# A change to a kernel

A Trainium2 kernel in raw Bass. Each change is traced through the code before it is run; then its result is given, and at the end why.

## The inputs

From the reference program:

~~~python
kernel_name = 'mk_seq_preln_d4_jaxref_r8_2510c3'
~~~

The reference program's inputs, by name, type and shape:

~~~text
L0_attn_hidden_states: float32 [8, 512, 128]
L0_attn_Wq: float32 [128, 128]
L0_attn_Wk: float32 [128, 128]
L0_attn_Wv: float32 [128, 128]
L0_attn_Wo: float32 [128, 128]
L0_ffn_Wv: float32 [128, 128]
L0_ffn_bv: float32 [128]
L0_ffn_Wg: float32 [8, 128]
L0_ffn_bg: float32 [8]
L0_ffn_Wp: float32 [8, 8, 128]
L0_ffn_alpha: float32 []
L0_ffn_g_r: float32 [8]
L0_ffn_b_r: float32 [8]
L0_ffn_g_c: float32 [8]
L0_ffn_b_c: float32 [8]
L0_ffn_W1: float32 [8, 32, 128]
L0_ffn_b1: float32 [8, 32]
L0_ffn_W2: float32 [8, 128, 32]
L0_ffn_b2: float32 [8, 128]
L1_attn_Wq: float32 [128, 128]
L1_attn_Wk: float32 [128, 128]
L1_attn_Wv: float32 [128, 128]
L1_attn_Wo: float32 [128, 128]
L1_attn_bo: float32 [128]
L1_attn_Wf: float32 [8, 64]
L1_attn_bf: float32 [64]
L1_ffn_router_w: float32 [16, 128]
L1_ffn_gate_up_proj: float32 [16, 128, 256]
L1_ffn_down_proj: float32 [16, 128, 128]
L1_ffn_shared_gate_w: float32 [512, 128]
L1_ffn_shared_up_w: float32 [512, 128]
L1_ffn_shared_down_w: float32 [128, 512]
L2_attn_WQ: float32 [128, 128]
L2_attn_WK: float32 [128, 128]
L2_attn_WV: float32 [128, 128]
L2_ffn_expert_sel: float32 [32, 128]
L2_ffn_keys: float32 [32, 128, 64]
L2_ffn_values: float32 [32, 64, 128]
L3_attn_norm1_w: float32 [128]
L3_attn_norm2_w: float32 [128]
L3_attn_dw_kernel: float32 [128, 1, 4]
L3_attn_dw_bias: float32 [128]
L3_attn_pw_w: float32 [128, 128]
L3_attn_pw_b: float32 [128]
L3_attn_x_proj_w: float32 [104, 8]
L3_attn_dt_proj_w: float32 [8, 8]
L3_attn_dt_proj_b: float32 [8]
L3_attn_A_log: float32 [16, 48]
L3_attn_out_proj_w: float32 [128, 128]
L3_attn_out_proj_b: float32 [128]
L3_attn_gate_w: float32 [256, 128]
L3_attn_up_w: float32 [256, 128]
L3_attn_down_w: float32 [128, 256]
L3_ffn_W_fc: float32 [512, 128]
L3_ffn_W_proj: float32 [128, 512]
~~~

## The kernel

This version passes the check below. Parts that the changes do not touch are left out, as marked.

~~~python
import numpy as np
import concourse.bass as bass
from concourse import mybir
from contextlib import ExitStack
NL = 8
D, T, NT = 128, 512, 4
BIGNEG = -1.7014118346046923e38
class Op:
    def __init__(self, eng, fn, waits, cost):
        self.eng, self.fn, self.waits, self.cost = eng, fn, waits, cost
        self.used, self.n, self.sem, self.end = False, 0, None, None
class Queues:
    NAMES = ("tensor", "vector", "scalar", "gpsimd", "sync")
    AFTER = dict(tensor=158, vector=92, scalar=116, gpsimd=26, sync=60)
    BEFORE = dict(tensor=72, vector=37, scalar=37, gpsimd=63, sync=70)
    def __init__(self):
        self.q = {e: [] for e in self.NAMES}
        self.free = {e: 0.0 for e in self.NAMES}
        self.into = None
    def put(self, eng, fn, *waits, sem=None, cost=100.0):
        flat = []
        for w in waits:
            flat += [w] if isinstance(w, Op) else [x for x in (w or []) if x is not None]
        for w in flat:
            w.used = True
        op = Op(eng, fn, flat, cost)
        op.sem = sem
        if self.into is None:
            self.place(op)
        else:
            self.into[eng].append(op)
        return op
    def start(self, op):
        t = self.free[op.eng]
        for w in op.waits:
            if w.end is None:
                return None
            t = max(t, w.end + self.BEFORE[op.eng])
        return t
    def place(self, op):
        t = self.start(op)
        self.free[op.eng] = t + (50.0 if op.sem is not None else op.cost)
        op.end = t + op.cost + self.AFTER[op.eng]
        self.q[op.eng].append(op)
    def merge(self, programs, ahead=120):
        held = [{e: [] for e in self.NAMES} for _ in programs]
        alive = [True] * len(programs)
        while True:
            for i, g in enumerate(programs):
                while alive[i] and sum(map(len, held[i].values())) < ahead:
                    self.into = held[i]
                    alive[i] = next(g, self) is not self
                    self.into = None
            best = None
            for i, h in enumerate(held):
                for e, ops in h.items():
                    if ops:
                        t = self.start(ops[0])
                        if t is not None and (best is None or t < best[0]):
                            best = (t, i, e)
            if best is None:
                break
            self.place(held[best[1]][best[2]].pop(0))
        assert not any(ops for h in held for ops in h.values())
    def number(self):
        for ops in self.q.values():
            n = 0
            for op in ops:
                if op.used and op.sem is None:
                    n += 1
                    op.n = n
    def emit(self, eng, name, sems):
        seen = {}
# ... lines 74 to 89 left out
def program(nc, x_d, w_d, out_d, cols, groups):
    f32, bf16, f32r = mybir.dt.float32, mybir.dt.bfloat16, mybir.dt.float32r
    ALU, ACT, AX = mybir.AluOpType, mybir.ActivationFunctionType, mybir.AxisListType.X
    NB = x_d.shape[1] // T
    W = w_d.shape[1]
    Q = Queues()
    ctx = ExitStack()
    with ctx:
        def sb(name, shape, dt=f32):
            return ctx.enter_context(nc.sbuf_tensor(name, shape, dt))
        def sem(name):
            return ctx.enter_context(nc.semaphore(name))
        wt = sb("wt", [128, W])
        sems = {e: sem("s_" + e) for e in Q.q}
        def wv(name):
            a, b = cols[name]
            return wt[:, a:b]
        def width(ap):
            n = 1
            for z in ap.shape[1:]:
                n *= z
            return n
        def pe(fn, *w, cost):
            return Q.put("tensor", fn, *w, cost=cost)
        def dve(fn, *w, n=512):
            return Q.put("vector", fn, *w, cost=62 + 1.05 * n)
        def act(fn, *w, n=512, ptr=0):
            return Q.put("scalar", fn, *w, cost=52 + 0.833 * n + 93 * ptr)
        def pool(fn, *w, cost):
            return Q.put("gpsimd", fn, *w, cost=cost)
        def mm(out, l, r, start, stop, *w, loose=False):
            n = width(r)
            c = max(64, n) / 2.4
            if r.dtype == f32 or (r.dtype == f32r and n < 256):
                c *= 4
            if n < 64:
                c *= 1.3
            return pe(lambda e: e.matmul(out, l, r, start=start, stop=stop, skip_group_check=loose), *w, cost=c)
        def tr(out, i, *w):
            n = i.shape[0]
            return pe(lambda e: e.transpose(out, i, wv("ident")[0:n, 0:n]), *w, cost=n * 0.95)
        def tt(out, a, b, op, *w):
            return dve(lambda e: e.tensor_tensor(out, a, b, op), *w, n=width(out))
        def ptt(out, a, b, op, *w):
            n = width(out)
            return pool(lambda e: e.tensor_tensor(out, a, b, op), *w, cost=160 * n + 300 if op == POW else 170 + 2.06 * n)
        def ts(out, a, s1, op0, s2, op1, *w):
            n = width(out) // 2 + 58 * sum(not isinstance(z, (int, float, type(None))) for z in (s1, s2))
            if op1 is None:
                return dve(lambda e: e.tensor_scalar(out, a, s1, None, op0), *w, n=n)
            return dve(lambda e: e.tensor_scalar(out, a, s1, s2, op0, op1), *w, n=n)
        def cp(out, a, *w):
            return dve(lambda e: e.tensor_copy(out, a), *w, n=width(out))
        def stt(out, a, s, b, op0, op1, *w):
            return dve(lambda e: e.scalar_tensor_tensor(out, a, s, b, op0, op1), *w, n=width(out))
        def red(out, a, op, *w, neg=None):
            return dve(lambda e: e.tensor_reduce(out, a, AX, op, negate=neg), *w, n=width(a))
        def rcp(out, a, *w):
            return dve(lambda e: e.reciprocal(out, a), *w, n=8 * width(out))
        def ac(out, a, f, *w, **kw):
            ptr = sum(not isinstance(z, (int, float)) for z in kw.values())
            return act(lambda e: e.activation(out, a, f, **kw), *w, n=width(out), ptr=ptr)
        MUL, ADD, SUB, MAX, LT, POW = ALU.mult, ALU.add, ALU.subtract, ALU.max, ALU.is_lt, ALU.pow
        COPY, IDN, EXP, TANH, SQR, RELU, LN, ABS = (ACT.Copy, ACT.Identity, ACT.Exp, ACT.Tanh, ACT.Square,
# ... lines 154 to 158 left out
        t_w, t_x = {}, {}
        def load_x(b, *w):
            dst = xt[b % 4]
            return Q.put("sync", lambda e: e.dma_start(dst[:, :], x_d[:, b * T:(b + 1) * T]), *w, sem=s_x[b], cost=2500)
        t_x[0] = load_x(0)
        for g, (a, b) in enumerate(groups):
            t_w[g] = Q.put("sync", lambda e, a=a, b=b: e.dma_start(wt[:, a:b], w_d[:, a:b]), t_w[g - 1] if g else None,
                           sem=s_w[g], cost=2000 + 2.9 * (b - a))
            if g == 0 and NB > 1:
                t_x[1] = load_x(1)
        for i in range(2, min(4, NB)):
            t_x[i] = load_x(i)
        identb = sb("identb", [128, 128], bf16)
        mqb = sb("mqb", [128, 128], bf16)
        half_b1 = sb("half_b1", [128, 2])
        bfb = sb("bfb", [128, 512], bf16)
        e3b = sb("e3b", [128, 1], bf16)
        gb2 = sb("gb2", [128, 4])
        Wc = sb("Wc", [128, 4 * 128])
        cb = sb("cb", [128, 1])
        negA = sb("negA", [128, 6])
        sel8 = sb("sel8", [128, 256], bf16)
        sel32 = sb("sel32", [128, 2048], bf16)
        repr_ = sb("repr", [128, 1024], f32r)
        C = {}
        def bf3(dst1, dst2, dst3, src, r1, r2, *w):
            d = cp(dst1, src, *w)
            d = tt(r1, src, dst1, SUB, d)
            d = cp(dst2, r1, d)
            d = tt(r2, r1, dst2, SUB, d)
            return cp(dst3, r2, d)
        def consts(o):
            C["id"] = cp(identb[:, :], wv("ident"), t_w[0])
            C["mq"] = cp(mqb[:, :], wv("mneg"))
            C["b1"] = ts(half_b1[:, :], wv("b1"), 0.5, MUL, None, None, t_w[1])
            a0 = ac(gb2[:, 0:1], wv("alpha"), EXP, t_w[1], scale=-1.0)
            a1 = ts(gb2[:, 1:2], gb2[:, 0:1], 1.0, ADD, None, None, a0)
            a2 = rcp(gb2[:, 2:3], gb2[:, 1:2], a1)
            ts(wv("gc"), wv("gc"), gb2[:, 2:3], MUL, None, None, a2)
            C["gb"] = ts(wv("bc"), wv("bc"), gb2[:, 2:3], MUL, None, None, a2)
            def select(dst, n, i, *w):
                v = dst.rearrange("p (e f) -> p e f", f=i)
                b = lambda k: wv("ident")[:, k * n:k * n + n].unsqueeze(2).to_broadcast([128, n, i])
                d = tt(v, b(0), b(1), ADD, *w)
                return tt(v, v, b(2), ADD, d)
            C["sel8"] = select(sel8[:, :], 8, 32, t_w[0])
            yield
            r1, r2, p = o.sm[:, 400:464], o.sm[:, 464:528], wv("bfrow")
            q0, q1, q2 = (o.sm[:, 304 + 32 * k:336 + 32 * k].bitcast(bf16) for k in range(3))
            d = bf3(q0, q1, q2, p, r1, r2, t_w[2])
            d = ts(r1, q0, wv("e012")[:, 0:1], MUL, None, None, d)
            d = stt(r1, q1, wv("e012")[:, 1:2], r1, MUL, ADD, d)
            d = stt(r1, q2, wv("e012")[:, 2:3], r1, MUL, ADD, d)
            d = cp(bfb[:, :].rearrange("p (c f) -> p c f", c=8), r1.unsqueeze(1).to_broadcast([128, 8, 64]), d)
            C["bf"] = cp(e3b[:, :], wv("e012")[:, 3:4], d)
            yield
            C["sel32"] = select(sel32[:, :], 32, 64)
            yield
            for d_ in range(8):
                C["rep"] = cp(repr_[:, 128 * d_:128 * d_ + 128].rearrange("p (h j) -> p h j", j=8),
                              wv("ident").rearrange("p (h j) -> p h j", j=8)[:, :, d_:d_ + 1].to_broadcast([128, 16, 8]))
            for k in range(4):
                C["conv"] = ts(Wc[:, 128 * k:128 * k + 128], wv("pwT"), wv("dw")[:, k:k + 1], MUL, None, None, t_w[6])
            m = mm(o.P[3][:, 0:1], wv("pwT"), wv("dwb"), True, True, t_w[6], o.f[3])
            o.f[3] = C["cb"] = tt(cb[:, :], o.P[3][:, 0:1], wv("pwb"), ADD, m)
            c0 = ac(negA[:, :], wv("Alog"), EXP, t_w[6])
            C["A"] = ts(negA[:, :], negA[:, :], -1.0, MUL, None, None, c0)
            yield
        class S:
            pass
        NTILE = 20
        def stream(s):
            o = S()
            o.P = [ctx.enter_context(nc.psum_tensor(f"P{s}{i}", [128, 512], f32)) for i in range(4)]
            o.M = sb(f"M{s}", [128, NTILE * T])
            o.T = [o.M[:, i * T:(i + 1) * T] for i in range(NTILE)]
            o.up = sb(f"up{s}", [128, T + 3])
            o.sm = sb(f"sm{s}", [128, 560])
            o.st = sb(f"st{s}", [128, 40])
            o.i2 = dve(lambda e: e.memset(o.up[:, :], 0.0))
            o.t = None
            o.f = [None] * 4
            return o
        def tiles(o, a, b):
            return o.M[:, a * T:b * T]
        def bcol(ap):
            return ap.to_broadcast([128, 128])
        def v3(ap, a):
            return ap.rearrange("p (a b) -> p a b", a=a)
        def to_tokens(o, x, b, xtok, *w):
            for j in range(4):
                m = tr(o.P[b][:, 128 * j:128 * j + 128], x[:, 128 * j:128 * j + 128], *w, o.f[b])
            o.f[b] = a = ac(xtok[:, :], o.P[b][:, :], COPY, m)
            return a
        def to_features(o, xtok, b, dst, *w, scale=None):
            for j in range(4):
                m = tr(o.P[b][:, 128 * j:128 * j + 128], xtok[:, 128 * j:128 * j + 128], w[j if len(w) == 4 else 0], o.f[b])
            if scale is None:
                o.f[b] = a = ac(dst, o.P[b][:, :], COPY, m)
            else:
                o.f[b] = a = ac(dst, o.P[b][:, :], COPY, m, scale=scale)
            return a
        XT = NTILE - 1
        def norm(o, x, t_in, dst):
            xk, st = o.T[XT], o.st
            a = to_tokens(o, x, 0, xk, t_in)
            b = [dve(lambda e, j=j: e.bn_stats(st[:, 6 * j:6 * j + 6], xk[:, 128 * j:128 * j + 128]), a, n=128)
                 for j in range(4)]
            for j in range(4):
                d = dve(lambda e, j=j: e.bn_aggr(st[:, 24 + 2 * j:26 + 2 * j], st[:, 6 * j:6 * j + 6]), b[j], n=8)
            d = ts(st[:, 32:36], st[:, 24:32].rearrange("p (j c) -> p j c", c=2)[:, :, 1], 1e-5, ADD, None, None, d)
            o.rs = p = ptt(st[:, 36:40], st[:, 32:36], wv("mhalf")[:, 0:4], POW, d)
            d = []
            for j in range(4):
                c = xk[:, 128 * j:128 * j + 128]
                d.append(ts(c, c, st[:, 24 + 2 * j:25 + 2 * j], SUB, st[:, 36 + j:37 + j], MUL, p))
            o.tt = d[3]
            o.t = to_features(o, xk, 1, dst, *d)
            yield
        def rms(o, xk, t_in, dst, gain, of_norm=False):
            st, y = o.st, o.T[XT - 1]
            if of_norm:
# ... lines 281 to 296 left out
            yield
        def topk_left(o, vals, k, mx, rep, fill, t_in):
            for j in range(4):
                m = dve(lambda e, j=j: e.max(mx[:, j, :], vals[:, j, :]), t_in, n=40)
            m = dve(lambda e: e.memset(mx[:, :, k:8], -3.0e38), m, n=32)
            for j in range(4):
                r = dve(lambda e, j=j: e.match_replace(rep[:, j, :], mx[:, j, :], vals[:, j, :], fill), m, n=40)
            return m, r
        def heads_out(o, wo, oA, oB, oq, oT, low, t_last):
            P, f = o.P, o.f
            b2 = [oA, oB]
            for i in range(2):
                f[2 + i] = a = ac(b2[i][0:72, :], P[2 + i][0:72, :], COPY, t_last[i])
                for w in range(4):
                    m = tr(P[i][:, 72 * w:72 * w + 72], b2[i][0:72, 128 * w:128 * w + 128], a, f[i])
                src = P[i][:, 0:288].rearrange("p (w h c) -> p w h c", w=4, c=9)
                rd = o.sm[:, 32 * i:32 * i + 32].rearrange("p (w h) -> p w h", w=4)
                if low is None:
                    d = rcp(rd, src[:, :, :, 8], m)
                else:
                    d = ts(rd, src[:, :, :, 8], low, MAX, None, None, m)
                    d = rcp(rd, rd, d)
                dst = oq[:, :].rearrange("p (w g h c) -> p w g h c", w=4, g=2, c=8)
                f[i] = to = tt(dst[:, :, i], src[:, :, :, 0:8], rd.unsqueeze(3).to_broadcast([128, 4, 8, 8]), MUL, d)
            t = to_features(o, oq, 2, oT[:, :], to)
            return mm(P[3][:, :], wo, oT[:, :], True, True, t, f[3])
        def attn0(o, x, t_in):
            P, f, Tt = o.P, o.f, o.T
            xn, q, oA, oB = Tt[0], Tt[1], Tt[XT], Tt[5]
            vam = tiles(o, 2, 5)[:, 0:1296]
            kTm = tiles(o, 5, 9)
            PTg = [tiles(o, 9, 13), tiles(o, 13, 17)]
            pq = [Tt[17], Tt[18]]
            negm = o.sm[:, 64:128].rearrange("p (w h) -> p w h", w=4)
            tz = pool(lambda e: e.memset(vam, 0.0), t_in, cost=1500)
            blk = vam.rearrange("p (g h c) -> p g h c", g=2, c=81)
            tz = pool(lambda e: e.memset(blk[:, :, :, 8:9], 1.0), tz, cost=200)
            yield from norm(o, x, t_in, xn[:, :])
            m = mm(P[0][:, :], wv("a0q"), xn[:, :], True, True, o.t, f[0])
            f[0] = tq = ac(q[:, :], P[0][:, :], COPY, m, scale=float(8.0 ** -0.5))
            mm(P[1][:, 0:128], wv("a0k"), xn[:, 0:128], True, True, f[1])
            m = mm(P[1][:, 128:256], xn[:, 0:128], wv("a0v"), True, True)
            tv = cp(blk[:, :, :, 0:8], P[1][:, 128:256].rearrange("p (g h c) -> p g h c", g=2, c=8), m, tz)
            f[1] = tk = tt(v3(kTm, 16), P[1][:, 0:128].unsqueeze(1).to_broadcast([128, 16, 128]),
                           wv("hm").unsqueeze(2).to_broadcast([128, 16, 128]), MUL, m)
            yield
            mq4 = mqb[:, :].unsqueeze(1).to_broadcast([128, 4, 128])
            pv = [None, None]
            units = [(g, w) for g in range(4) for w in range(4)]
            sb_ = [0, 1]
            te = {}
            last = [None, None]
            def score(n):
                g, w = units[n]
                b = n % 2
                mm(P[b][:, :], q[:, 128 * w:128 * w + 128], kTm[:, 512 * g:512 * g + 512], True, False, tq, tk, f[b])
                m = mm(v3(P[b][:, :], 4), identb[:, :], mq4, False, True, C["id"], C["mq"])
                nm = negm[:, w, 4 * g:4 * g + 4]
                r = red(nm, v3(P[b][:, :], 4), MAX, m, neg=True)
                p = pq[n % 2]
                for h in range(4):
                    a = ac(p[:, 128 * h:128 * h + 128], P[b][:, 128 * h:128 * h + 128], EXP, r, te.get(n - 2),
                           bias=negm[:, w, 4 * g + h:4 * g + h + 1])
                f[b] = a
                return a
            nxt = score(0)
            yield
            for n, (g, w) in enumerate(units):
                cur = nxt
                if n < 15:
                    nxt = score(n + 1)
                yield
                p = pq[n % 2]
                PT = PTg[g % 2].rearrange("p (h w q) -> p h w q", h=4, w=4)
                tb = 3 if g < 2 else 2
                for h in range(4):
                    m = tr(P[tb][:, 128 * h:128 * h + 128], p[:, 128 * h:128 * h + 128], cur, f[tb])
                te[n] = m
                if n % 2:
                    f[tb] = tp = cp(PT[:, :, w, :], v3(P[tb][:, :], 4), m, pv[g % 2])
                else:
                    f[tb] = tp = ac(PT[:, :, w, :], v3(P[tb][:, :], 4), COPY, m, pv[g % 2])
                tpp = (tp, tprev) if w else (tp,)
                tprev = tp
                yield
# ... lines 382 to 406 left out
            yield
        def silu_times(g, other, th, s, dst, t_g, t_oth, *fr):
            a = ac(th, g, TANH, t_g, *fr, scale=0.5)
            d = stt(s, th, 1.0, g, ADD, MUL, a)
            return d, stt(dst, s, 0.5, other, MUL, MUL, d, t_oth)
        def gates_to_rows(o, g, n, gp, r1, r2, b, dst, t_in):
            z = dve(lambda e: e.memset(gp.bitcast(f32), 0.0), t_in, n=256)
            gv = gp.rearrange("p (j c) -> p j c", j=4)
            d = bf3(gv[:, :, 0:n], gv[:, :, n:2 * n], gv[:, :, 2 * n:3 * n], g, r1, r2, z)
            for j in range(4):
                m = mm(o.P[b][:, 128 * j:128 * j + 128], gv[:, j, :], identb[:, :], True, True, d, o.f[b])
            o.f[b] = a = ac(dst, o.P[b][:, :], COPY, m)
            return a
        def bfw(tile, i=0):
            return tile[:, 256 * i:256 * i + 256].bitcast(bf16)
        def ffn0(o, x, t_in):
            P, f, Tt, sm = o.P, o.f, o.T, o.sm
            xn, VT, rp, p2 = Tt[0], Tt[1], Tt[2], Tt[3]
# ... lines 425 to 484 left out
            for c in range(2):
                m = mm(P[3][:, :], wv("f0w1")[:, 128 * c:128 * c + 128], VT[:, :], True, True, f[3])
                a0 = ac(hb[:, :], P[3][:, :], IDN, m, tg, bias=wv("b1")[:, c:c + 1])
                f[3] = a = ac(th[:, :], P[3][:, :], TANH, a0, C["b1"], scale=0.5, bias=half_b1[:, c:c + 1])
                d = stt(s1[:, :], th[:, :], 1.0, hb[:, :], ADD, MUL, a)
                tg = stt(hg[c][:, :], s1[:, :], 0.5, wb[c][:, :], MUL, MUL, d, tw[c])
                yield
            mm(P[0][:, :], wv("f0b2")[:, 0:128], wb[0][:, :], True, False, f[0], tw[0])
            mm(P[0][:, :], wv("f0b2")[:, 128:256], wb[1][:, :], False, False, tw[1])
            mm(P[0][:, :], wv("f0w2")[:, 0:128], hg[0][:, :], False, False, tg)
            m = mm(P[0][:, :], wv("f0w2")[:, 128:256], hg[1][:, :], False, True)
            d = tt(x, x, VT[:, :], ADD, m, tv)
            f[0] = o.t = tt(x, x, P[0][:, :], ADD, m, d)
            yield
        def attn1(o, x, t_in):
            P, f, Tt = o.P, o.f, o.T
            xn, qT, kT, oA, oB = Tt[0], Tt[1], Tt[2], Tt[3], Tt[4]
            qf = [Tt[5], Tt[6]]
            kf = [tiles(o, 7, 9), tiles(o, 9, 11)]
            va = tiles(o, 11, 13)[:, 0:576].rearrange("p (j h c) -> p j h c", j=4, c=9)
            kvm = tiles(o, 13, 15)[:, 0:576].rearrange("p (c n) -> p c n", c=8)
            ti = pool(lambda e: e.memset(tiles(o, 11, 13)[:, 0:576], 1.0), t_in, cost=800)
            yield from norm(o, x, t_in, xn[:, :])
            m = mm(P[0][:, :], wv("a1k"), xn[:, :], True, True, o.t, f[0], t_w[2])
            f[0] = tk = ac(kT[:, :], P[0][:, :], COPY, m)
            for j in range(4):
                m = mm(P[2][:, 128 * j:128 * j + 128], xn[:, 128 * j:128 * j + 128], wv("a1v"), True, True, f[2])
            f[2] = tv = cp(va[:, :, :, 0:8].rearrange("p j h c -> p (j h) c"),
                           P[2][:, :].rearrange("p (g c) -> p g c", c=8), m, ti)
            m = mm(P[1][:, :], wv("a1q"), xn[:, :], True, True, f[1])
            f[1] = tq = ac(qT[:, :], P[1][:, :], COPY, m)
            yield
            done = [None, None]
            tkf = [None, None]
            def features(j):
                k = kf[j % 2]
                for c in range(2):
                    mm(P[c][:, :], kT[:, 128 * j:128 * j + 128], wv("a1f")[:, 512 * c:512 * c + 512], True, False, tk, f[c])
                    m = mm(P[c][:, :], bcol(e3b[:, 0:1]), bfb[:, :], False, True, C["bf"])
                    f[c] = tkf[j % 2] = ac(k[:, 512 * c:512 * c + 512], P[c][:, :], RELU, m, done[j % 2])
            features(0)
            yield
            for j in range(4):
                if j < 3:
                    features(j + 1)
                yield
                k = kf[j % 2]
                for c in range(8):
                    g = c // 4
                    m = mm(P[2 + g][:, 72 * (c % 4):72 * (c % 4) + 72], k[:, 128 * c:128 * c + 128],
                           va[:, j, 8 * g:8 * g + 8, :].rearrange("p h c -> p (h c)"), j == 0 and c % 4 == 0, j == 3,
                           tkf[j % 2], tv, f[2 + g], loose=True)
                done[j % 2] = m
                yield
            for g in range(2):
                f[2 + g] = tkv = tt(kvm[:, 4 * g:4 * g + 4, :], v3(P[2 + g][:, 0:288], 4), v3(wv("kvmask"), 4), MUL, m)
            yield
            used = [None, None]
            last = [None, None]
            ta = [None] * 8
            def qfeat(c):
                b = c % 2
                m = mm(P[b][:, :], wv("a1f")[:, 128 * c:128 * c + 128], qT[:, :], True, True, tq, f[b])
                f[b] = ta[c] = ac(qf[b][:, :], P[b][:, :], RELU, m, used[b], bias=wv("bf2"))
            qfeat(0)
            for c in range(8):
                if c < 7:
                    qfeat(c + 1)
                g = c // 4
                used[c % 2] = last[g] = mm(P[2 + g][0:72, :], kvm[:, c, :], qf[c % 2][:, :], c % 4 == 0, c % 4 == 3,
                                           ta[c], tkv, f[2 + g])
                yield
            m = heads_out(o, wv("a1o"), oA, oB, qf[0], qf[1], 1e-6, last)
            f[3] = o.t = stt(x, P[3][:, :], wv("a1bo"), x, ADD, ADD, m)
            yield
        def ffn1(o, x, t_in):
            P, f, Tt, sm = o.P, o.f, o.T, o.sm
            xn, xs, xk = Tt[0], Tt[1], Tt[XT]
            th, s1, t1, tm = [Tt[2], Tt[3]], [Tt[4], Tt[5]], [Tt[6], Tt[7]], [Tt[8], Tt[9]]
            mp, mT = bfw(Tt[10], 0), bfw(Tt[10], 1)
            yield from norm(o, x, t_in, xn[:, :])
            tx = o.t
            for j in range(4):
# ... lines 568 to 613 left out
            yield
        def attn2(o, x, t_in):
            P, f, Tt, sm = o.P, o.f, o.T, o.sm
            xn, qT, kT, Vs = Tt[0], Tt[1], Tt[2], Tt[3]
# ... lines 618 to 674 left out
            yield
        def ffn2(o, x, t_in):
            P, f, Tt, sm = o.P, o.f, o.T, o.sm
            xn = Tt[0]
# ... lines 679 to 698 left out
            def up(c):
                i = c % 2
                m = mm(P[2][:, :], wv("f2k")[:, 128 * c:128 * c + 128], xn[:, :], True, True, f[2], tx)
                f[2] = a = ac(rl[i][:, :], P[2][:, :], RELU, m, um[i])
                b = (1, 3)[i]
                m = mm(P[b][:, :], sel32[:, 128 * c:128 * c + 128], gT, True, True, tgT, f[b], C["sel32"])
                f[b] = tr_[i] = tt(hg[i][:, :], rl[i][:, :], P[b][:, :], MUL, m, a, um[i])
# ... lines 706 to 714 left out
            yield
        def attn3(o, x, t_in):
            P, f, Tt, sm = o.P, o.f, o.T, o.sm
            xn, xh = Tt[0], Tt[1]
            dt, du = Tt[2], Tt[3]
            r_ = lambda z: z.bitcast(f32r)
            dr = [o.xr[:, i * T:(i + 1) * T] for i in range(4)]
            Bc = [Tt[4], Tt[5], Tt[6], Tt[7], Tt[18], Tt[19]]
            dub, aa, bb, xg = [Tt[8], Tt[9]], [Tt[10], Tt[11], Tt[12]], [Tt[13], Tt[14], Tt[15]], [Tt[16], Tt[17]]
            up = o.up[:, :]
            yield from norm(o, x, t_in, xn[:, :])
            tx = o.t
            yield from rms(o, Tt[XT], o.tt, up[:, 3:3 + T], wv("n1w"), of_norm=True)
            for k in range(4):
                m = mm(P[0][:, :], Wc[:, 128 * k:128 * k + 128], up[:, k:k + T], k == 0, k == 3, o.t, o.i2, f[0],
                       C["conv"], C["cb"])
            f[0] = th_ = ac(xh[:, :], P[0][:, :], IDN, m, bias=cb[:, 0:1])
            yield
            m = mm(P[1][:, :], wv("dtx"), xh[:, :], True, True, th_, f[1])
            f[1] = a = ac(Tt[10][:, :], P[1][:, :], COPY, m)
            m = mm(P[2][:, :], wv("dtp"), Tt[10][:, :], True, True, a, f[2])
            f[2] = tb = ac(Tt[11][:, :], P[2][:, :], IDN, m, bias=wv("dtb"))
# ... lines 737 to 742 left out
            for c in range(6):
                b = 1 + c % 2
                m = mm(P[b][:, :], wv("WB")[:, 128 * c:128 * c + 128], xh[:, :], True, True, th_, f[b])
                f[b] = tB = ac(Bc[c][:, :], P[b][:, :], COPY, m)
            d = stt(Tt[12][:, :], Tt[13][:, :], -1.0, Tt[12][:, :], ADD, SUB, dw, az)
            d = tt(Tt[12][:, :], Tt[12][:, :], Tt[15][:, :], MUL, d, ae)
            d = tt(Tt[14][:, :], Tt[14][:, :], Tt[12][:, :], SUB, d)
            tdt = stt(dt[:, :], Tt[11][:, :], 0.0, Tt[14][:, :], MAX, ADD, d)
            tdu = tt(du[:, :], dt[:, :], xh[:, :], MUL, tdt, th_)
            d = cp(dr[0], dt[:, :], tdt)
            d1 = tt(dr[1], dt[:, :], dr[0].bitcast(f32), SUB, d)
            d = cp(dr[2], du[:, :], tdu)
            d2 = tt(dr[3], du[:, :], dr[2].bitcast(f32), SUB, d)
            yield
            NR = 3
            sc, hm_, xm = [None] * NR, [None] * NR, [None, None]
            dtr = [Tt[2], Tt[3]]
            udt, udu = [None, None], [None, None]
            tdtr, tdub, txg = [None] * 8, [None] * 8, [None] * 8
            def rep(d_, j):
                R = repr_[:, 128 * d_:128 * d_ + 128]
                mm(P[0][:, :], R, dr[j], True, False, d2 if j else d1, f[0], C["rep"])
                return mm(P[0][:, :], R, dr[j + 1], False, True)
            def rep_dt(d_, m):
                f[0] = tdtr[d_] = ac(dtr[d_ % 2][:, :], P[0][:, :], COPY, m, udt[d_ % 2])
            def rep_du(d_, m):
                f[0] = tdub[d_] = ac(dub[d_ % 2][:, :], P[0][:, :], COPY, m, udu[d_ % 2])
            def out_y(d_):
                xm[d_ % 2] = mm(P[3][:, :], wv("sumd")[:, 8 - d_:136 - d_], xg[d_ % 2][:, :], d_ == 0, d_ == 7, txg[d_], f[3])
                return xm[d_ % 2]
            def gather(n, ts_):
                d_, c = n // 6, n % 6
                i = d_ % 2
                g = 1 + i
                hm_[n % NR] = m = mm(P[g][:, :], wv("WC")[:, 128 * c:128 * c + 128], bb[n % NR][:, :], c == 0, c == 5, ts_, f[g])
                if c == 5:
                    f[g] = m
            def times_x(d_, m):
                f[1 + d_ % 2] = txg[d_] = tt(xg[d_ % 2][:, :], xh[:, :], P[1 + d_ % 2][:, :], MUL, m, xm[d_ % 2])
            rep_dt(0, rep(0, 0))
            rep_du(0, rep(0, 2))
            yield
            ts_ = None
            for n in range(48):
                d_, c = n // 6, n % 6
                i, k = d_ % 2, n % NR
                ta = ac(aa[k][:, :], dtr[i][:, :], EXP, tdtr[d_], sc[k], C["A"], scale=negA[:, c:c + 1])
                if c == 5:
                    tb_ = tt(bb[k][:, :], dub[i][:, :], Bc[c][:, :], MUL, tdub[d_], tB, hm_[k])
                    udt[i], udu[i] = ta, [tb_, tbp]
                else:
                    tbp = tb_ = ptt(bb[k][:, :], dub[i][:, :], Bc[c][:, :], MUL, tdub[d_], tB, hm_[k])
# ... lines 795 to 834 left out
            yield
        def ffn3(o, x, t_in):
            P, f, Tt = o.P, o.f, o.T
            xn, r, n0, n1, tmp, accu = Tt[0], [Tt[1], Tt[2]], Tt[3], [Tt[4], Tt[5]], Tt[6], Tt[7]
# ... lines 839 to 842 left out
            def up(c):
                i = c % 2
                b = 2 + i
                m = mm(P[b][:, :], wv("f3c")[:, 128 * c:128 * c + 128], xn[:, :], True, True, tx, f[b], t_w[7])
                f[b] = a = ac(r[i][:, :], P[b][:, :], RELU, m, um[i])
                tr_[i] = ac(r[i][:, :], r[i][:, :], SQR, a)
# ... lines 849 to 868 left out
        LAYERS = [attn0, ffn0, attn1, ffn1, attn2, ffn2, attn3, ffn3][:NL]
        t_out = []
        def run(s, o):
            if s == 0:
                yield from consts(o)
            for b in todo:
                x = xt[b % 4][:, :]
                t = [t_x[b], o.t]
                for layer in LAYERS:
                    yield from layer(o, x, t)
                    t = o.t
                tout = Q.put("sync", lambda e, x=x, b=b: e.dma_start(out_d[:, b * T:(b + 1) * T], x), t, sem=s_o[b],
                             cost=2500)
                t_out.append(tout)
                if b + 4 < NB:
                    t_x[b + 4] = load_x(b + 4, tout)
                yield
        todo = iter(range(NB))
        streams = [stream(s) for s in range(2)]
        for s, o in enumerate(streams):
            o.xr = sb(f"xr{s}", [128, 4 * T], f32r)
        Q.merge([run(s, streams[s]) for s in range(2)])
        Q.put("sync", lambda e: e.nop(), *t_out)
        Q.number()
        block = ctx.enter_context(nc.Block())
        @block.sync
        def _(e):
            Q.emit(e, "sync", sems)
        @block.tensor
        def _(e):
            Q.emit(e, "tensor", sems)
        @block.vector
        def _(e):
            Q.emit(e, "vector", sems)
        @block.scalar
        def _(e):
            Q.emit(e, "scalar", sems)
        @block.gpsimd
        def _(e):
            Q.emit(e, "gpsimd", sems)
def layout(I):
    f = np.float32
    cols, parts, groups, at = {}, [], [], 0
    def add(name, a):
        nonlocal at
        a = np.asarray(a, f)
        full = np.zeros((128, a.shape[1]), f)
        full[:a.shape[0]] = a
        cols[name] = (at, at + a.shape[1])
        parts.append(full)
        at += a.shape[1]
    def group():
        groups.append((groups[-1][1] if groups else 0, at))
    def lhs(w):
        return np.ascontiguousarray(np.asarray(w).T)
    def rows(v):
        return np.broadcast_to(np.asarray(v).reshape(1, -1), (128, np.asarray(v).size))
    def col(v, n=1):
        return np.tile(np.asarray(v).reshape(-1), n).reshape(-1, 1)
    def bd(blk):
        blk = np.asarray(blk)
        n = blk.shape[1]
        z = np.zeros((128, 16 * n), f)
        for h in range(16):
            z[8 * h:8 * h + 8, n * h:n * h + n] = blk
        return z
    def chunks(w):
        w = np.asarray(w)
        c = w.shape[0] // 128
        return w.reshape(c, 128, w.shape[1]).transpose(1, 0, 2).reshape(128, -1)
    p = np.arange(128)
    eye = np.eye(128, dtype=f)
    add("ident", eye)
    tri = np.where(p[None, :] > p[:, None], f(BIGNEG), f(0))
    add("mneg", tri)
    add("hm", (p[:, None] // 8 == np.arange(16)[None]).astype(f))
    add("mhalf", np.full((128, 8), -0.5, f))
    add("phalf", np.full((128, 32), 0.5, f))
    for n, k in (("a0q", "Wq"), ("a0k", "Wk"), ("a0v", "Wv"), ("a0o", "Wo")):
        add(n, lhs(I["L0_attn_" + k]))
    group()
    add("f0v", lhs(I["L0_ffn_Wv"]))
    add("f0bv", col(I["L0_ffn_bv"]))
    add("f0rp", np.concatenate([lhs(I["L0_ffn_Wg"]), lhs(np.asarray(I["L0_ffn_Wp"]).reshape(64, 128))], 1))
    add("f0bg", rows(I["L0_ffn_bg"]))
    add("gr", rows(I["L0_ffn_g_r"]))
    add("br", rows(I["L0_ffn_b_r"]))
    add("gc", rows(I["L0_ffn_g_c"]))
    add("bc", rows(I["L0_ffn_b_c"]))
    add("alpha", rows(I["L0_ffn_alpha"]))
    add("f0w1", lhs(np.asarray(I["L0_ffn_W1"]).reshape(256, 128)))
    add("b1", np.asarray(I["L0_ffn_b1"]).reshape(2, 128).T)
    add("f0w2", chunks(np.asarray(I["L0_ffn_W2"]).transpose(0, 2, 1).reshape(256, 128)))
    b2 = np.zeros((128, 256), f)
    for e in range(8):
        b2[32 * (e % 4), 128 * (e // 4):128 * (e // 4) + 128] = np.asarray(I["L0_ffn_b2"])[e]
    add("f0b2", b2)
    group()
    for n, k in (("a1q", "Wq"), ("a1k", "Wk"), ("a1v", "Wv"), ("a1o", "Wo")):
        add(n, np.asarray(I["L1_attn_" + k]))
    add("a1bo", col(I["L1_attn_bo"]))
    add("a1f", bd(I["L1_attn_Wf"]))
    add("bf2", col(I["L1_attn_bf"], 2))
    add("bfrow", rows(I["L1_attn_bf"]))
    add("e012", np.concatenate([eye[:, 0:3], eye[:, 0:3].sum(1, keepdims=True, dtype=f)], 1))
    km = np.zeros((128, 4, 72), f)
    for c in range(4):
        km[0:64, c, 18 * c:18 * c + 9] = 1
        km[64:128, c, 18 * c + 9:18 * c + 18] = 1
    add("kvmask", km.reshape(128, -1))
    group()
    add("f1r", lhs(I["L1_ffn_router_w"]))
    add("f1sg", lhs(I["L1_ffn_shared_gate_w"]))
    add("f1su", lhs(I["L1_ffn_shared_up_w"]))
    add("f1sd", chunks(lhs(I["L1_ffn_shared_down_w"])))
    add("f1gu", np.asarray(I["L1_ffn_gate_up_proj"]).transpose(1, 0, 2).reshape(128, -1))
    add("f1d", np.asarray(I["L1_ffn_down_proj"]).transpose(1, 0, 2).reshape(128, -1))
    group()
# ... lines 987 to 1024 left out
def kernel(**inputs):
# ... lines 1026 to 1028 left out
    B = x.shape[0]
# ... lines 1030 to 1033 left out
    x_d = nc.dram_tensor("in_x", xT.shape, f32, kind="ExternalInput").ap()
    w_d = nc.dram_tensor("in_w", w.shape, f32, kind="ExternalInput").ap()
    out_d = nc.dram_tensor("out_0", xT.shape, f32, kind="ExternalOutput").ap()
# ... lines 1037 to 1041 left out
~~~

## The check

Each version is built for the chip and then run in the instruction-level simulator with its race detector on. The run must end, and the outputs must be finite and agree with the reference within bounds. A version can fail by a data race, a semaphore race, a deadlock, NaN or inf, wrong values, a read of memory that it has not written, or a refusal by the build. The simulator fills memory that was never written with NaN and refuses most reads of bytes that still belong to an earlier tile.

## Change 1, to the kernel above

~~~diff
--- before.py
+++ after.py
@@ -171,8 +171,7 @@
         identb = sb("identb", [128, 128], bf16)
         mqb = sb("mqb", [128, 128], bf16)
         half_b1 = sb("half_b1", [128, 2])
-        bfb = sb("bfb", [128, 512], bf16)
-        e3b = sb("e3b", [128, 1], bf16)
+        wfs = sb("wfs", [128, 256], f32r)
         gb2 = sb("gb2", [128, 4])
         Wc = sb("Wc", [128, 4 * 128])
         cb = sb("cb", [128, 1])
@@ -203,14 +202,11 @@
                 return tt(v, v, b(2), ADD, d)
             C["sel8"] = select(sel8[:, :], 8, 32, t_w[0])
             yield
-            r1, r2, p = o.sm[:, 400:464], o.sm[:, 464:528], wv("bfrow")
-            q0, q1, q2 = (o.sm[:, 304 + 32 * k:336 + 32 * k].bitcast(bf16) for k in range(3))
-            d = bf3(q0, q1, q2, p, r1, r2, t_w[2])
-            d = ts(r1, q0, wv("e012")[:, 0:1], MUL, None, None, d)
-            d = stt(r1, q1, wv("e012")[:, 1:2], r1, MUL, ADD, d)
-            d = stt(r1, q2, wv("e012")[:, 2:3], r1, MUL, ADD, d)
-            d = cp(bfb[:, :].rearrange("p (c f) -> p c f", c=8), r1.unsqueeze(1).to_broadcast([128, 8, 64]), d)
-            C["bf"] = cp(e3b[:, :], wv("e012")[:, 3:4], d)
+            lo, hi, raw = o.sm[:, 0:256], o.sm[:, 256:512], wv("a1f")
+            d = cp(wfs[:, :], raw, t_w[2])
+            d = tt(lo, raw, wfs[:, :].bitcast(f32), SUB, d)
+            d = ts(hi, wfs[:, :].bitcast(f32), wv("hl")[:, 0:1], MUL, None, None, d)
+            C["wfs"] = stt(wfs[:, :], lo, wv("hl")[:, 1:2], hi, MUL, ADD, d)
             yield
             C["sel32"] = select(sel32[:, :], 32, 64)
             yield
@@ -226,7 +222,7 @@
             yield
         class S:
             pass
-        NTILE = 20
+        NTILE = 19
         def stream(s):
             o = S()
             o.P = [ctx.enter_context(nc.psum_tensor(f"P{s}{i}", [128, 512], f32)) for i in range(4)]
@@ -324,21 +320,31 @@
             P, f, Tt = o.P, o.f, o.T
             xn, q, oA, oB = Tt[0], Tt[1], Tt[XT], Tt[5]
             vam = tiles(o, 2, 5)[:, 0:1296]
-            kTm = tiles(o, 5, 9)
-            PTg = [tiles(o, 9, 13), tiles(o, 13, 17)]
-            pq = [Tt[17], Tt[18]]
+            ks, kst, qst = o.R[0], o.R[1:3], o.R[3:5]
+            PTg = [tiles(o, 6, 10), tiles(o, 10, 14)]
+            pq = [Tt[14], Tt[15]]
             negm = o.sm[:, 64:128].rearrange("p (w h) -> p w h", w=4)
             tz = pool(lambda e: e.memset(vam, 0.0), t_in, cost=1500)
             blk = vam.rearrange("p (g h c) -> p g h c", g=2, c=81)
             tz = pool(lambda e: e.memset(blk[:, :, :, 8:9], 1.0), tz, cost=200)
             yield from norm(o, x, t_in, xn[:, :])
-            m = mm(P[0][:, :], wv("a0q"), xn[:, :], True, True, o.t, f[0])
-            f[0] = tq = ac(q[:, :], P[0][:, :], COPY, m, scale=float(8.0 ** -0.5))
-            mm(P[1][:, 0:128], wv("a0k"), xn[:, 0:128], True, True, f[1])
-            m = mm(P[1][:, 128:256], xn[:, 0:128], wv("a0v"), True, True)
-            tv = cp(blk[:, :, :, 0:8], P[1][:, 128:256].rearrange("p (g h c) -> p g h c", g=2, c=8), m, tz)
-            f[1] = tk = tt(v3(kTm, 16), P[1][:, 0:128].unsqueeze(1).to_broadcast([128, 16, 128]),
-                           wv("hm").unsqueeze(2).to_broadcast([128, 16, 128]), MUL, m)
+            for g in range(4):
+                m = mm(P[1][0:96, 128 * g:128 * g + 128], wv("a0k")[:, 96 * g:96 * g + 96], xn[:, 0:128], True, True, o.t, f[1])
+            a = ac(ks[0:96, :], P[1][0:96, :], COPY, m)
+            f[1] = tks_ = tt(ks[64:96, :], P[1][64:96, :], ks.bitcast(f32)[64:96, :], SUB, a)
+            m = mm(P[0][:, 0:128], xn[:, 0:128], wv("a0v"), True, True, f[0])
+            f[0] = tv = cp(blk[:, :, :, 0:8], P[0][:, 0:128].rearrange("p (g h c) -> p g h c", g=2, c=8), m, tz)
+            tqs, tks, used = [None] * 4, [None] * 4, [None] * 4
+            def stacks(g, b):
+                i = g % 2
+                m = mm(P[b][0:96, :], wv("a0q")[:, 96 * g:96 * g + 96], xn[:, :], True, True, o.t, f[b])
+                sc = float(8.0 ** -0.5)
+                a = ac(qst[i][0:96, :], P[b][0:96, :], COPY, m, used[g - 2] if g > 1 else None, scale=sc)
+                f[b] = tqs[g] = stt(qst[i][32:64, :], P[b][32:64, :], sc, qst[i].bitcast(f32)[32:64, :], MUL, SUB, a)
+                args = (v3(kst[i][0:96, :], 4), ks.bitcast(f32)[0:96, 128 * g:128 * g + 128].unsqueeze(1).to_broadcast([96, 4, 128]),
+                        wv("hms")[0:96, :].unsqueeze(2).to_broadcast([96, 4, 128]), MUL, tks_, used[g - 2] if g > 1 else None)
+                tks[g] = ptt(*args) if g else tt(*args)
+            stacks(0, 2)
             yield
             mq4 = mqb[:, :].unsqueeze(1).to_broadcast([128, 4, 128])
             pv = [None, None]
@@ -349,7 +355,8 @@
             def score(n):
                 g, w = units[n]
                 b = n % 2
-                mm(P[b][:, :], q[:, 128 * w:128 * w + 128], kTm[:, 512 * g:512 * g + 512], True, False, tq, tk, f[b])
+                used[g] = mm(P[b][:, :], qst[g % 2][0:96, 128 * w:128 * w + 128], kst[g % 2][0:96, :], True, False,
+                             tqs[g], tks[g], f[b])
                 m = mm(v3(P[b][:, :], 4), identb[:, :], mq4, False, True, C["id"], C["mq"])
                 nm = negm[:, w, 4 * g:4 * g + 4]
                 r = red(nm, v3(P[b][:, :], 4), MAX, m, neg=True)
@@ -369,6 +376,8 @@
                 p = pq[n % 2]
                 PT = PTg[g % 2].rearrange("p (h w q) -> p h w q", h=4, w=4)
                 tb = 3 if g < 2 else 2
+                if w == 1 and g < 3:
+                    stacks(g + 1, tb)
                 for h in range(4):
                     m = tr(P[tb][:, 128 * h:128 * h + 128], p[:, 128 * h:128 * h + 128], cur, f[tb])
                 te[n] = m
@@ -498,61 +507,83 @@
             yield
         def attn1(o, x, t_in):
             P, f, Tt = o.P, o.f, o.T
-            xn, qT, kT, oA, oB = Tt[0], Tt[1], Tt[2], Tt[3], Tt[4]
+            xn, oA, oB = Tt[0], Tt[3], Tt[4]
             qf = [Tt[5], Tt[6]]
-            kf = [tiles(o, 7, 9), tiles(o, 9, 11)]
+            kf = [Tt[7], Tt[8]]
             va = tiles(o, 11, 13)[:, 0:576].rearrange("p (j h c) -> p j h c", j=4, c=9)
             kvm = tiles(o, 13, 15)[:, 0:576].rearrange("p (c n) -> p c n", c=8)
-            ti = pool(lambda e: e.memset(tiles(o, 11, 13)[:, 0:576], 1.0), t_in, cost=800)
+            kst, qst = o.R[1:3], o.R[3:5]
+            ti = pool(lambda e: e.memset(tiles(o, 11, 13)[:, 0:576], 1.0), t_in, cost=600)
+            to = pool(lambda e: e.memset(o.xr[:, T:5 * T].bitcast(f32), 1.0), t_in, cost=1700)
             yield from norm(o, x, t_in, xn[:, :])
-            m = mm(P[0][:, :], wv("a1k"), xn[:, :], True, True, o.t, f[0], t_w[2])
-            f[0] = tk = ac(kT[:, :], P[0][:, :], COPY, m)
-            for j in range(4):
-                m = mm(P[2][:, 128 * j:128 * j + 128], xn[:, 128 * j:128 * j + 128], wv("a1v"), True, True, f[2])
+            for j in range(4):
+                m = mm(P[2][:, 128 * j:128 * j + 128], xn[:, 128 * j:128 * j + 128], wv("a1v"), True, True, o.t, f[2], t_w[2])
             f[2] = tv = cp(va[:, :, :, 0:8].rearrange("p j h c -> p (j h) c"),
                            P[2][:, :].rearrange("p (g c) -> p g c", c=8), m, ti)
-            m = mm(P[1][:, :], wv("a1q"), xn[:, :], True, True, f[1])
-            f[1] = tq = ac(qT[:, :], P[1][:, :], COPY, m)
-            yield
-            done = [None, None]
-            tkf = [None, None]
-            def features(j):
-                k = kf[j % 2]
-                for c in range(2):
-                    mm(P[c][:, :], kT[:, 128 * j:128 * j + 128], wv("a1f")[:, 512 * c:512 * c + 512], True, False, tk, f[c])
-                    m = mm(P[c][:, :], bcol(e3b[:, 0:1]), bfb[:, :], False, True, C["bf"])
-                    f[c] = tkf[j % 2] = ac(k[:, 512 * c:512 * c + 512], P[c][:, :], RELU, m, done[j % 2])
+            yield
+            turn = 0
+            def bank():
+                nonlocal turn
+                turn ^= 1
+                return turn
+            def stack(dst, w, g, *wait):
+                b = bank()
+                m = mm(P[b][0:96, :], wv(w)[:, 96 * g:96 * g + 96], xn[:, :], True, True, o.t, f[b])
+                a = ac(dst[0:96, :], P[b][0:96, :], COPY, m, to, *wait)
+                f[b] = d = tt(dst[32:64, :], P[b][32:64, :], dst.bitcast(f32)[32:64, :], SUB, a)
+                return d
+            tks, tkf = [None] * 4, [None] * 8
+            mk, done = [None] * 4, [None] * 8
+            def features(u):
+                g, i = u // 2, u % 2
+                b = bank()
+                for j in range(2):
+                    m = mm(P[b][:, 256 * j:256 * j + 256], kst[g % 2][0:98, 256 * i + 128 * j:256 * i + 128 * j + 128],
+                           wfs[0:98, :], True, True, tks[g], to, f[b], C["wfs"])
+                mk[g] = m
+                f[b] = tkf[u] = ac(kf[i][:, :], P[b][:, :], RELU, m, done[u - 2] if u > 1 else None)
+            tks[0] = stack(kst[0], "a1k", 0)
+            tks[1] = stack(kst[1], "a1k", 1)
             features(0)
             yield
-            for j in range(4):
-                if j < 3:
-                    features(j + 1)
-                yield
-                k = kf[j % 2]
-                for c in range(8):
-                    g = c // 4
-                    m = mm(P[2 + g][:, 72 * (c % 4):72 * (c % 4) + 72], k[:, 128 * c:128 * c + 128],
-                           va[:, j, 8 * g:8 * g + 8, :].rearrange("p h c -> p (h c)"), j == 0 and c % 4 == 0, j == 3,
-                           tkf[j % 2], tv, f[2 + g], loose=True)
-                done[j % 2] = m
-                yield
-            for g in range(2):
-                f[2 + g] = tkv = tt(kvm[:, 4 * g:4 * g + 4, :], v3(P[2 + g][:, 0:288], 4), v3(wv("kvmask"), 4), MUL, m)
-            yield
+            for u in range(8):
+                g, i = u // 2, u % 2
+                if u < 7:
+                    features(u + 1)
+                if i == 1 and g < 2:
+                    tks[g + 2] = stack(kst[g % 2], "a1k", g + 2, mk[g])
+                for j in range(2):
+                    for c in (2 * g, 2 * g + 1):
+                        h = c // 4
+                        done[u] = mm(P[2 + h][:, 72 * (c % 4):72 * (c % 4) + 72],
+                                     kf[i][:, 256 * j + 128 * (c % 2):256 * j + 128 * (c % 2) + 128],
+                                     va[:, 2 * i + j, 8 * h:8 * h + 8, :].rearrange("p h c -> p (h c)"),
+                                     i == 0 and j == 0 and c % 4 == 0, i == 1 and j == 1, tkf[u], tv, f[2 + h], loose=True)
+                if u == 3:
+                    f[2] = tkv0 = tt(kvm[:, 0:4, :], v3(P[2][:, 0:288], 4), v3(wv("kvmask"), 4), MUL, done[u])
+                yield
+            f[3] = tkv1 = tt(kvm[:, 4:8, :], v3(P[3][:, 0:288], 4), v3(wv("kvmask"), 4), MUL, done[7])
             used = [None, None]
             last = [None, None]
             ta = [None] * 8
+            tqs, mq = [None] * 4, [None] * 4
             def qfeat(c):
-                b = c % 2
-                m = mm(P[b][:, :], wv("a1f")[:, 128 * c:128 * c + 128], qT[:, :], True, True, tq, f[b])
-                f[b] = ta[c] = ac(qf[b][:, :], P[b][:, :], RELU, m, used[b], bias=wv("bf2"))
+                b, g = bank(), c // 2
+                mq[g] = m = mm(P[b][:, :], wfs[0:98, 128 * (c % 2):128 * (c % 2) + 128], qst[g % 2][0:98, :], True, True,
+                               tqs[g], to, f[b])
+                f[b] = ta[c] = ac(qf[c % 2][:, :], P[b][:, :], RELU, m, used[c % 2])
+            tqs[0] = stack(qst[0], "a1q", 0)
+            tqs[1] = stack(qst[1], "a1q", 1)
             qfeat(0)
+            yield
             for c in range(8):
                 if c < 7:
                     qfeat(c + 1)
+                if c % 2 == 0 and 2 <= c < 6:
+                    tqs[c // 2 + 1] = stack(qst[(c // 2 + 1) % 2], "a1q", c // 2 + 1, mq[c // 2 - 1])
                 g = c // 4
                 used[c % 2] = last[g] = mm(P[2 + g][0:72, :], kvm[:, c, :], qf[c % 2][:, :], c % 4 == 0, c % 4 == 3,
-                                           ta[c], tkv, f[2 + g])
+                                           ta[c], tkv1 if g else tkv0, f[2 + g])
                 yield
             m = heads_out(o, wv("a1o"), oA, oB, qf[0], qf[1], 1e-6, last)
             f[3] = o.t = stt(x, P[3][:, :], wv("a1bo"), x, ADD, ADD, m)
@@ -718,9 +749,9 @@
             xn, xh = Tt[0], Tt[1]
             dt, du = Tt[2], Tt[3]
             r_ = lambda z: z.bitcast(f32r)
-            dr = [o.xr[:, i * T:(i + 1) * T] for i in range(4)]
-            Bc = [Tt[4], Tt[5], Tt[6], Tt[7], Tt[18], Tt[19]]
-            dub, aa, bb, xg = [Tt[8], Tt[9]], [Tt[10], Tt[11], Tt[12]], [Tt[13], Tt[14], Tt[15]], [Tt[16], Tt[17]]
+            dr = o.R[0:4]
+            Bc = [Tt[4], Tt[5], Tt[6], Tt[7], Tt[17], Tt[18]]
+            dub, aa, bb, xg = [Tt[8], Tt[9]], [Tt[10], Tt[11], Tt[12]], [Tt[13], Tt[14], Tt[15]], Tt[16]
             up = o.up[:, :]
             yield from norm(o, x, t_in, xn[:, :])
             tx = o.t
@@ -755,7 +786,7 @@
             d2 = tt(dr[3], du[:, :], dr[2].bitcast(f32), SUB, d)
             yield
             NR = 3
-            sc, hm_, xm = [None] * NR, [None] * NR, [None, None]
+            sc, hm_, xm = [None] * NR, [None] * NR, [None]
             dtr = [Tt[2], Tt[3]]
             udt, udu = [None, None], [None, None]
             tdtr, tdub, txg = [None] * 8, [None] * 8, [None] * 8
@@ -768,8 +799,8 @@
             def rep_du(d_, m):
                 f[0] = tdub[d_] = ac(dub[d_ % 2][:, :], P[0][:, :], COPY, m, udu[d_ % 2])
             def out_y(d_):
-                xm[d_ % 2] = mm(P[3][:, :], wv("sumd")[:, 8 - d_:136 - d_], xg[d_ % 2][:, :], d_ == 0, d_ == 7, txg[d_], f[3])
-                return xm[d_ % 2]
+                xm[0] = mm(P[3][:, :], wv("sumd")[:, 8 - d_:136 - d_], xg[:, :], d_ == 0, d_ == 7, txg[d_], f[3])
+                return xm[0]
             def gather(n, ts_):
                 d_, c = n // 6, n % 6
                 i = d_ % 2
@@ -778,7 +809,7 @@
                 if c == 5:
                     f[g] = m
             def times_x(d_, m):
-                f[1 + d_ % 2] = txg[d_] = tt(xg[d_ % 2][:, :], xh[:, :], P[1 + d_ % 2][:, :], MUL, m, xm[d_ % 2])
+                f[1 + d_ % 2] = txg[d_] = tt(xg[:, :], xh[:, :], P[1 + d_ % 2][:, :], MUL, m, xm[0])
             rep_dt(0, rep(0, 0))
             rep_du(0, rep(0, 2))
             yield
@@ -886,7 +917,8 @@
         todo = iter(range(NB))
         streams = [stream(s) for s in range(2)]
         for s, o in enumerate(streams):
-            o.xr = sb(f"xr{s}", [128, 4 * T], f32r)
+            o.xr = sb(f"xr{s}", [128, 5 * T], f32r)
+            o.R = [o.xr[:, i * T:(i + 1) * T] for i in range(5)]
         Q.merge([run(s, streams[s]) for s in range(2)])
         Q.put("sync", lambda e: e.nop(), *t_out)
         Q.number()
@@ -936,15 +968,19 @@
         w = np.asarray(w)
         c = w.shape[0] // 128
         return w.reshape(c, 128, w.shape[1]).transpose(1, 0, 2).reshape(128, -1)
+    def thrice(w):
+        return np.concatenate([w[:, 32 * (i // 3):32 * (i // 3) + 32] for i in range(12)], 1)
     p = np.arange(128)
     eye = np.eye(128, dtype=f)
     add("ident", eye)
     tri = np.where(p[None, :] > p[:, None], f(BIGNEG), f(0))
     add("mneg", tri)
-    add("hm", (p[:, None] // 8 == np.arange(16)[None]).astype(f))
+    add("hms", (p[:, None] % 32 // 8 == np.arange(4)[None]).astype(f))
     add("mhalf", np.full((128, 8), -0.5, f))
     add("phalf", np.full((128, 32), 0.5, f))
-    for n, k in (("a0q", "Wq"), ("a0k", "Wk"), ("a0v", "Wv"), ("a0o", "Wo")):
+    for n, k in (("a0q", "Wq"), ("a0k", "Wk")):
+        add(n, thrice(lhs(I["L0_attn_" + k])))
+    for n, k in (("a0v", "Wv"), ("a0o", "Wo")):
         add(n, lhs(I["L0_attn_" + k]))
     group()
     add("f0v", lhs(I["L0_ffn_Wv"]))
@@ -964,13 +1000,20 @@
         b2[32 * (e % 4), 128 * (e // 4):128 * (e // 4) + 128] = np.asarray(I["L0_ffn_b2"])[e]
     add("f0b2", b2)
     group()
-    for n, k in (("a1q", "Wq"), ("a1k", "Wk"), ("a1v", "Wv"), ("a1o", "Wo")):
+    for n, k in (("a1q", "Wq"), ("a1k", "Wk")):
+        add(n, thrice(np.asarray(I["L1_attn_" + k])))
+    for n, k in (("a1v", "Wv"), ("a1o", "Wo")):
         add(n, np.asarray(I["L1_attn_" + k]))
     add("a1bo", col(I["L1_attn_bo"]))
-    add("a1f", bd(I["L1_attn_Wf"]))
-    add("bf2", col(I["L1_attn_bf"], 2))
-    add("bfrow", rows(I["L1_attn_bf"]))
-    add("e012", np.concatenate([eye[:, 0:3], eye[:, 0:3].sum(1, keepdims=True, dtype=f)], 1))
+    wf = np.zeros((98, 256), f)
+    for r in range(12):
+        h = r % 4
+        wf[8 * r:8 * r + 8, 64 * h:64 * h + 64] = np.asarray(I["L1_attn_Wf"])
+    wf[96:98] = np.tile(np.asarray(I["L1_attn_bf"]), 4)
+    add("a1f", wf)
+    hl = np.zeros((128, 2), f)
+    hl[0:64, 0] = hl[96, 0] = hl[64:96, 1] = hl[97, 1] = 1
+    add("hl", hl)
     km = np.zeros((128, 4, 72), f)
     for c in range(4):
         km[0:64, c, 18 * c:18 * c + 9] = 1
~~~

### Trace

**1. Inventory, in diff order.**
- Shared tiles: `bfb` and `e3b` go; `wfs` [128,256] f32r arrives.
- `consts`: scratch is `o.sm[:, 0:512]`; it builds `wfs` from `a1f` and `hl`.
- `NTILE` 20 to 19, so `XT` is 18 and the rms scratch is tile 17.
- `attn0`: `ks` is R[0], `kst` R[1:3], `qst` R[3:5]; `PTg` tiles 6-13, `pq` 14-15; `stacks` uses bank 2, later `tb`.
- `score`: f32r product over 96 rows. The unit loop calls `stacks(g + 1, tb)` at w == 1.
- `attn1`: `stack`, `features`, `qfeat` and `bank()` over banks 0 and 1; ones from a Pool memset.
- `attn3`: `dr` is R[0:4]; `Bc` ends in tiles 17, 18; one `xg`, tile 16; `xm` has one entry.
- `xr` is 5 T wide, `o.R` five slices.
- `layout`: `thrice`, `hms`, new `a1f`, `hl`; `hm`, `bf2`, `bfrow`, `e012` removed.

**2. Space.** Tiles give back 2 x 2048 B and `xr` takes 2 x 2048 B. `wfs` replaces `bfb` byte for byte. `wt` changes by 512 + 512 - 768 - 12 - 1 - 64 - 2 = +177 columns, 708 B. The growth is small and no total can be formed from the printed lines.

**3. `wfs` construction.** The copy waits `t_w[2]`; `a1f` and `hl` both lie in the third group. Then `lo = raw - wfs`, `hi = wfs * hl[:,0]`, and `stt(wfs, lo, hl[:,1], hi, MUL, ADD, d)`. Each operation waits its predecessor, so the rewrite of `wfs` follows both reads. `add` pads 98 rows to 128, so all rows exist. Rows 0-63 and 96 become the high part, 64-95 and 97 the low part. Could `lo` in `sm` meet `negm` at 64:128? `negm` is written by VectorE in `score`, traced after the `consts` generator ends. The Trainium skill's page on TensorE calls the VectorE queue strict FIFO, but that is start order. Completion is forced too: `C["wfs"]` is followed on VectorE by `d` chains. The `negm` write comes after norm's waited statistics operations, which must pass behind the same queue. Closed.

**4. Head algebra, attn0.** `thrice` makes 12 blocks of 32; columns 96g..96g+95 repeat channels 32g..32g+31 three times. `ks` gets all 96 rows rounded, then rows 64-95 become P minus the rounded value. `qst` has its low part at 32-63. The sum is qh·kh + ql·kh + qh·kl, the low-low term absent. `hms[p] = p % 32 // 8` selects one of four heads per 128 key columns; `kst` is 4 x 128 = 512 wide, matching the old `kTm[:, 512*g]` slice. Only the low-low term is dropped.

**5. Legality of those operands.** `tt(ks[64:96], P[1][64:96], ks.bitcast(f32)[64:96])` has one PSUM input and one SBUF input. The Pool multiply reads and writes SBUF only. The PSUM write of `a0k` is M=96, N=128, four times with start, each column range closed by itself, so a cleared bit harms nothing. Score operands are both f32r; the bf16 mask matmul then adds across all 128 output rows, whose bits the first matmul set.

**6. Slot reuse, attn0.** stacks(0,2) and stacks(1,3) use slots 0 and 1 with no earlier user in the layer; the layer's `o.t` follows the previous block. At g=1, w=1, stacks(2,3) waits `used[0]`; score(3), the last read of slot 0, was traced at n=2. At g=2, w=1 (n=9), stacks(3,2) waits `used[1]`, set by score(7). score(4), traced at n=3, finds `tqs[1]` set at n=1; score(12), traced at n=11, finds `tqs[3]` from n=9. Every reference is backward, so no cycle.

**7. Banks, attn0.** `ks` copy and subtraction are ordered by `a`; score(1) waits `f[1] = tks_`. score(0) waits `f[0] = tv`. At w=1 `stacks` waits `f[tb] = tp`, the last transpose copy, and leaves `f[tb] = tqs`; the four transposes then wait it. Does stacks(0,2) disturb the output accumulation in bank 2? The PV lines are left out; `f[2]` holds the release for them.

**8. Ones rows, attn1.** Who writes rows 96-97 of R[1:5]? `memset(o.xr[:, T:5 * T].bitcast(f32), 1.0)` writes all 128 rows. `stack`'s copy of rows 0-95 waits `to`, and `features` and `qfeat` wait `to`. The memset waits `t_in`, ffn0's result, which follows every score read. It writes as f32 into bytes that a matmul reads as f32r; 1.0 is exact under any rounding. Whether the builder wants an f32r producer, the Trainium skill does not say. This stays a risk, with no printed line failing it.

**9. Key loop, attn1.** features(0), tokens 0-255, group 0; u=0 traces features(1). At u=1 features(2) uses `kst[1]`, then `stack(kst[0], .., 2, mk[0])` follows features(1)'s matmul. At u=3 features(4) uses `tks[2]` from u=1, then `kst[1]` is refilled after `mk[1]`. At u=5 features(6) uses `tks[3]`. `kf[i]` waits `done[u - 2]`. Last trip u=7 traces no feature. `bank()` alternates and each use takes and replaces `f[b]`.

**10. Bits in banks 2 and 3.** Start comes at u=0, c=0, j=0 and clears bank 2. c=1, and at u=2 c=2 and 3, find clear bits and overwrite; later j and i add. The PSUM page's idiom of one first flag per bank with disjoint columns is met. Bank 3 starts at u=4, c=4. The mask of bank 2 waits `done[3]`, whose matmul is the last there; bank 3 waits `done[7]`. Earlier V data in bank 2 is released by `f[2] = tv`. Token index `2 * i + j` matches 256i + 128j.

**11. Query loop.** qfeat(1) sets `mq[0]` at c=0; at c=2 `stack(qst[0], .., 2, mq[0])`; qfeat(4) is traced at c=3. At c=4 `stack(qst[1], .., 3, mq[1])`; qfeat(6) at c=5. `qfeat` omits `C["wfs"]`, but every key matmul before it on the same TensorE queue already waited it. Bias rows: ones times high plus ones times low replace `bf2`. `kvm` halves wait `tkv0`/`tkv1`. `heads_out` reuses `qf[0]` only after transposes, which TensorE completes after c=7's matmul.

**12. attn3 and tiles.** `dr` needs four slices and all are f32r. rms scratch 17 and `xk` 18 are read before `Bc[4]`, `Bc[5]` are written, through `o.t` then `th_`. Does one `xg` break ordering? `times_x` waits `xm[0]`, correct if out_y(d-1) is traced before times_x(d). The calling lines are left out, as are lines of attn2, ffn1 and ffn2.

**13. Weighing.** No printed line gives a race, cycle, unwritten read or algebra error. The riskiest new access is the 98-row read of `kst`, closed by the `to` wait and full-height memset. Residual risks are the f32-typed producer of an f32r operand and the unseen call order around `xg`. The forecast is a pass.

Verdict before the run: it passes the check (chance of passing: 76 in 100).

### Result

The version passed the check.

## Why change 1 passed

A near version failed with a data race:

~~~text
RaceCondition: Serialization hazard (Pool instruction with Q7 core 6 writing SBUF partitions 96-111 then Pool instruction with Q7 core 0 writing SBUF partitions 96-111): the earlier instruction is Pool instruction #21 and engine Pool is only synchronized with Pool instructions through #20 when the current instruction issues; two Q7 cores both reading, or both writing, the same 16 SBUF partitions at the same time can corrupt data and hang the Pool engine (seen on trn2 hardware). Make the Pool engine wait for the earlier instruction's completion before it issues the current one.
Earlier instruction:
[cut]
~~~

From that version to this one:

~~~diff
--- before.py
+++ after.py
@@ -515,5 +515,5 @@
             kst, qst = o.R[1:3], o.R[3:5]
             ti = pool(lambda e: e.memset(tiles(o, 11, 13)[:, 0:576], 1.0), t_in, cost=600)
-            to = pool(lambda e: e.memset(o.xr[96:98, T:5 * T].bitcast(f32), 1.0), t_in, cost=1700)
+            to = pool(lambda e: e.memset(o.xr[:, T:5 * T].bitcast(f32), 1.0), t_in, cost=1700)
             yield from norm(o, x, t_in, xn[:, :])
             for j in range(4):
@@ -530,5 +530,5 @@
                 b = bank()
                 m = mm(P[b][0:96, :], wv(w)[:, 96 * g:96 * g + 96], xn[:, :], True, True, o.t, f[b])
-                a = ac(dst[0:96, :], P[b][0:96, :], COPY, m, *wait)
+                a = ac(dst[0:96, :], P[b][0:96, :], COPY, m, to, *wait)
                 f[b] = d = tt(dst[32:64, :], P[b][32:64, :], dst.bitcast(f32)[32:64, :], SUB, a)
                 return d
~~~

The easiest place to break was the ones fill in `attn1`. Stack rows 96 and 97 must hold 1.0, but the passing version fills every partition: `memset(o.xr[:, T:5 * T].bitcast(f32), 1.0)`.

The near version filled only `o.xr[96:98, ...]`. Pool cores are counted from the operand's start partition, so core 0 served rows from 96. A full-height Pool instruction has core 6 on partitions 96-111. `ti`, traced just before, is full-height, and both wait only `t_in`. The likely pair is therefore `ti` then `to`; the message names only the cores and #21, and the merged other stream also feeds Pool.

The message gives the rule: two Q7 cores both reading, or both writing, the same 16 partitions need a wait on the earlier instruction's completion. The GPSIMD page supports it, since consecutive Pool instructions are no barrier between cores. From start 0, each core keeps its own partitions in both instructions. The new Pool multiply `ptt(*args)` on rows 0:96 starts at 0 too.

The full-height fill also writes rows 0-95, which ScalarE then fills. The added `to` in `ac(dst[0:96, :], ..., COPY, m, to, *wait)` orders these writes. A full-height fill without that wait is not run.

The trace in hindsight. The forecast was right. Step 8 came closest: it names the memset over all 128 rows and the `to` wait, which close the unwritten-row and overwrite risks. It never asks which Q7 core serves which partitions, so the hazard in the near run went untested; step 5 checks the Pool multiply only for its memory. The 177 columns and the slot and bank trips recount correctly. The result settles for the checker the doubt in step 8 about an f32-typed fill under f32r reads. It also settles the single `xg` order in step 12, which rested on left-out calls, and the bank 2 question in step 7, which rested on left-out output lines. On a chip none of these is run.

To carry over. When a change adds a Pool instruction on a partition slice, compare its start partition with nearby Pool instructions on the same partitions: a different start can put another Q7 core on the same 16 partitions, and if both instructions read, or both write, them, a completion wait or an explicit drain is then needed. If the slice is widened to keep the start, check who else writes the added rows.
